# A change to a kernel

A Trainium2 kernel in raw Bass. Each change is traced through the code before it is run; then its result is given, and at the end why.

## The inputs

From the reference program:

~~~python
kernel_name = 'mk_early_fusion_d1_tok_img768_r4_2a2ab4'
~~~

The reference program's inputs, by name, type and shape:

~~~text
x: float32 [32, 3, 96, 96]
txt: float32 [32, 128, 192]
L0_tok_ln1_g: float32 [768]
L0_tok_ln1_b: float32 [768]
L0_tok_W_lin: float32 [768, 192]
L0_tok_b_lin: float32 [192]
L0_tok_ln2_g: float32 [192]
L0_tok_ln2_b: float32 [192]
L0_tok_pos_embedding: float32 [1, 37, 192]
L0_tok_cls_token: float32 [1, 1, 192]
L0_attn_Wq: float32 [192, 192]
L0_attn_bq: float32 [192]
L0_attn_Wk: float32 [192, 192]
L0_attn_bk: float32 [192]
L0_attn_Wv: float32 [192, 192]
L0_attn_bv: float32 [192]
L0_ffn_ln1_g: float32 [192]
L0_ffn_ln1_b: float32 [192]
L0_ffn_in_w: float32 [576, 192]
L0_ffn_in_b: float32 [576]
L0_ffn_out_w: float32 [192, 192]
L0_ffn_out_b: float32 [192]
L0_ffn_mlp_w1: float32 [192, 768]
L0_ffn_mlp_b1: float32 [768]
L0_ffn_mlp_w2: float32 [768, 192]
L0_ffn_mlp_b2: float32 [192]
L0_ffn_ln2_g: float32 [192]
L0_ffn_ln2_b: float32 [192]
L0_ffn_gate_w: float32 [4, 192]
L0_ffn_gate_b: float32 [4]
L0_ffn_exp_w1: float32 [4, 192, 768]
L0_ffn_exp_b1: float32 [4, 768]
L0_ffn_exp_w2: float32 [4, 768, 192]
L0_ffn_exp_b2: float32 [4, 192]
~~~

## The kernel

This version passes the check below. Parts that the changes do not touch are left out, as marked.

~~~python
from contextlib import ExitStack
import numpy as np
import concourse.bass as bass
from concourse import mybir
F32 = mybir.dt.float32
F32R = mybir.dt.float32r
ALU = mybir.AluOpType
ACT = mybir.ActivationFunctionType
AX_X = mybir.AxisListType.X
I32 = mybir.dt.int32
P = 128
B = 32
# ... lines 13 to 15 left out
S = NIMG + NTXT
# ... lines 17 to 19 left out
HID = 768
NH = 12
HD = D // NH
NE = 4
NF = NE + 1
PAIRS = B // 2
KP = PD // P
KH = HID // P
# ... lines 28 to 30 left out
TB = 120
TG = 4
GT = TB * TG
GROUPS = B * S // GT
ROWS = B * S
assert GROUPS * GT == ROWS
TOPK = 2
RC = D + NE + 1
XBUF = 3
EARLY_GROUPS = GROUPS - 4
EARLY = -(-(EARLY_GROUPS * GT * TOPK - NE * (GT - 1)) // GT)
TILES = (ROWS * TOPK) // GT + NE - 1
# ... lines 43 to 61 left out
class Steps:
# ... lines 63 to 66 left out
    def link(self, ins):
        self.k += 1
        ins.then_inc(self.sem, 1)
        self.eng.wait_ge(self.sem, self.base + self.k)
    def link_aggregate(self, ins, pad):
        self.link(ins)
        self.eng.memset(pad, 0.0)
def build_program(nc, a, out):
    ctx = ExitStack()
    def sem(name):
        return ctx.enter_context(nc.semaphore(name))
# ... lines 78 to 83 left out
    PS = ctx.enter_context(nc.psum_tensor("PS", [P, 8, 512], F32))
    ident = sb(ctx, "ident", [P, P])
    eps_half = sb(ctx, "minus_half", [P, 8])
    pad = sb(ctx, "pad", [P, 1])
    euler = sb(ctx, "euler", [TB, TG, NE])
    b1c = sb(ctx, "b1c", [P, NF, KH])
    g2c = sb(ctx, "g2c", [P, 2])
    b2c = sb(ctx, "b2c", [P, 2])
    gwf = sb(ctx, "gwf", [P, 2, NE])
# ... lines 93 to 134 left out
    mx = sb(one, "mx", [P, 6, 6])
# ... lines 136 to 144 left out
        at = 0
# ... lines 146 to 159 left out
    rw1 = sb(one, "rw1", [P, NF, 2, HID])
    rw2 = sb(one, "rw2", [P, NF, KH, D])
    rb2 = sb(one, "rb2", [1, NF, D])
# ... lines 163 to 173 left out
    w2r = sb(two, "w2r", [P, NF, KH, 2 * D], F32R)
    b2r = sb(two, "b2r", [P, NF, D], F32R)
# ... lines 176 to 182 left out
    lg = sb(two, "lg", [TB, TG, NE])
# ... lines 184 to 191 left out
    den = sb(two, "den", [TB, TG])
    flag = sb(two, "flag", [TB, 4])
    nth = sb(two, "nth", [TB, TOPK])
    region = sb(two, "region", [TB, NE])
    carry = sb(two, "carry", [TB, NE])
    pos = sb(two, "pos", [TB, TG, NE])
# ... lines 198 to 200 left out
    tile_i = sb(two, "tile_i", [TB, TILES])
    tile_rows = sb(two, "tile_rows", [TB, TILES])
# ... lines 203 to 210 left out
    passed = sb(two, "passed", [TB, TILES, NE - 1])
    chosen = sb(two, "chosen", [TB, TILES, NE])
    tile_expert = sb(two, "tile_expert", [TB, TILES])
    tile_start = sb(two, "tile_start", [TB, TILES])
    one_hot = sb(two, "one_hot", [TB, TILES, NE])
    plan = sb(two, "plan", [TB, 2, TILES], I32)
    cs4 = sb(two, "cs4", [TB, TG, NE])
    cs = sb(two, "cs", [TB, TILES, TG])
    ids = sb(two, "ids", [TB, TILES, TG], I32)
# ... lines 220 to 222 left out
    ZF = sb(two, "ZF", [P, 2, GT])
    earlier_f = ZF[0:TB, 0, 0:TB]
    HH = sb(two, "HH", [TB, TG, D])
    X2 = sb(two, "X2", [TB, TG, D])
    X = sb(two, "X", [TB, XBUF, TG, D])
    GF = sb(two, "GF", [P, 3, GT])
    GH0 = sb(two, "GH0", [P, KH, GT], F32R)
    GL0 = sb(two, "GL0", [P, KH, GT], F32R)
    R = sb(two, "R", [TB, 2, TG, RC])
    GH1 = sb(two, "GH1", [P, KH, GT], F32R)
    GL1 = sb(two, "GL1", [P, KH, GT], F32R)
    GH, GL = (GH0, GH1), (GL0, GL1)
# ... lines 235 to 245 left out
    dve_step = sem("dve_step")
    pool_step = sem("pool_step")
# ... lines 248 to 289 left out
    raw_in = [sem(f"raw_in{f}") for f in range(NF)]
# ... lines 291 to 294 left out
    w2lo_ready = sem("w2lo_ready")
# ... lines 296 to 301 left out
    actT_ready = sem("actT_ready")
# ... lines 303 to 305 left out
    ldiff_ready = sem("ldiff_ready")
    lexp_ready = sem("lexp_ready")
    sel_ready = sem("sel_ready")
    prefix_ps = sem("prefix_ps")
    prefix_read_done = sem("prefix_read_done")
# ... lines 311 to 313 left out
    gelu_ready = sem("gelu_ready")
    high_ready = sem("high_ready")
    hid_ready = sem("hid_ready")
    down_ps = sem("down_ps")
    down_read = sem("down_read")
# ... lines 319 to 340 left out
    HALF = (range(KH // 2), range(KH // 2, KH))
    def xbuf(i):
        return (i + 1) % 2
# ... lines 344 to 349 left out
    def _(sp):
# ... lines 351 to 379 left out
        def load_raw(f):
            s = raw_in[f]
            w1 = a["mlp_w1"] if f == 0 else a["exp_w1"][f - 1]
            w2 = a["mlp_w2"] if f == 0 else a["exp_w2"][f - 1]
            sp.dma_start(rw1[:, f, 0, :], w1[0:P, :]).then_inc(s, 16)
            for r in range(2):
                sp.dma_start(rw1[64 * r:64 * r + 64, f, 1, :], w1[P:D, :]).then_inc(s, 16)
            sp.dma_start(rw2[:, f, :, :], w2.rearrange("(k p) d -> p k d", p=P)).then_inc(s, 16)
        vec(b1c[:, 0, :], a["mlp_b1"])
        vec(b1c[:, 1:NF, :], a["exp_b1"])
# ... lines 390 to 394 left out
        vec(rb2[0:1, 1:NF, :], a["exp_b2"].rearrange("(o e) d -> o e d", o=1))
        vec(gwf[:, 0, :], a["gate_wT"][0:P, :])
        for r in range(2):
            vec(gwf[64 * r:64 * r + 64, 1, :], a["gate_wT"][P:D, :])
        vec(gbb[:, :], bc(a["gate_b"], P))
        for f in range(NF):
# ... lines 401 to 428 left out
        def step(n):
            if n + XBUF < GROUPS:
                sp.wait_ge(var2_ready, n + 1)
                load_x(n + XBUF)
            sp.wait_ge(acc_init, n + 1)
            sp.dma_start(rows(out, n), HH[:, :, :]).then_inc(base_stored, 16)
            sp.wait_ge(base_stored, 16 * n + 16)
            if n + 1 < GROUPS:
                load_hh(n + 1)
        load_hh(0)
        for f in range(1, NF):
            sp.wait_ge(w1lo_ready, f + 1)
            sp.dma_start(w1d[f - 1], w1_parts(f).rearrange("p a h -> p (a h)").bitcast(F32)).then_inc(w1_stored, 16)
        for n in range(GROUPS - 2):
            step(n)
# ... lines 444 to 456 left out
        lists_ready(EARLY_GROUPS, 1)
# ... lines 458 to 460 left out
        for n in range(GROUPS - 2, GROUPS):
            step(n)
        for i in range(2, TILES):
# ... lines 464 to 468 left out
            sp.wait_ge(up_ps, (GROUPS + i - 1) * KH)
            load_w1(i, i % 2)
        for w in range(2):
            sp.wait_ge(added[w], 16 * TG * ((TILES + 1 - w) // 2))
        assert nvec[0] == NVEC, nvec
    @block.gpsimd
    def _(pool):
        nc.gpsimd.memset(XP[:, :], 0.0).then_inc(zeroed, 1)
        nc.gpsimd.memset(ow[0:64, 1, :], 0.0)
        nc.gpsimd.memset(ident[:, :], 0.0).then_inc(ident_ready, 1)
        pool.wait_ge(ident_ready, 1)
        nc.gpsimd.affine_select(out=ident[:, :], in_=ident[:, :], compare_op=ALU.not_equal, fill=1.0, base=0,
                                pattern=[[-1, P]], channel_multiplier=1).then_inc(ident_ready, 1)
        nc.gpsimd.memset(eps_half[:, :], -0.5).then_inc(pool_step, 1)
        nc.gpsimd.memset(XA[:, :, D:DA], 1.0).then_inc(pool_step, 1)
        nc.gpsimd.iota(head_at[:, :], [[-HD, 4]], base=64, channel_multiplier=1).then_inc(pool_step, 1)
        nc.gpsimd.memset(image_of[:, :], 0.0)
        nc.gpsimd.memset(PX[:, :, :, S:NTXT + 64], 0.0).then_inc(pool_step, 1)
# ... lines 487 to 494 left out
        last.then_inc(pool_step, 1)
        pool.wait_ge(pool_step, 5)
# ... lines 497 to 505 left out
        def pre(j, x1_before):
# ... lines 507 to 516 left out
            for t in range(3):
                last = nc.gpsimd.tensor_tensor(UB[:, t, :], U[:, t, :], ob[:, :], ALU.add)
# ... lines 519 to 524 left out
        nc.gpsimd.memset(tri[:, :, :], 1.0).then_inc(pool_step, 1)
        pool.wait_ge(pool_step, 6)
        nc.gpsimd.affine_select(out=tri[:, :, :], in_=tri[:, :, :], compare_op=ALU.is_gt, fill=0.0, base=0,
                                pattern=[[1, NE], [-1, NE]], channel_multiplier=0).then_inc(pool_step, 1)
        nc.gpsimd.memset(earlier_f[:, :], 1.0).then_inc(pool_step, 1)
        pool.wait_ge(pool_step, 8)
        nc.gpsimd.affine_select(out=earlier_f[:, :], in_=earlier_f[:, :], compare_op=ALU.is_gt, fill=0.0, base=0,
                                pattern=[[1, TB]], channel_multiplier=-1).then_inc(pool_step, 1)
        pool.wait_ge(pool_step, 9)
        nc.gpsimd.memset(ZF[64:P, 1, :], 0.0).then_inc(pool_step, 1)
        pool.wait_ge(pool_step, 10)
        for e in range(NE):
            nc.gpsimd.memset(region[:, e:e + 1], float(e * REGION))
            nc.gpsimd.memset(carry[:, e:e + 1], float(e * REGION))
# ... lines 539 to 541 left out
        nc.gpsimd.iota(plan[:, 0, :], [[1, TILES]], base=0, channel_multiplier=0)
        nc.gpsimd.iota(plan[:, 1, :], [[GT, TILES]], base=0, channel_multiplier=0).then_inc(pool_step, 1)
        def acc(n):
            pool.wait_ge(hh_in, n * 16 + 16)
            nc.gpsimd.tensor_tensor(HH[:, :, :], X2[:, :, :], HH[:, :, :], ALU.add).then_inc(acc_init, 1)
        def lexp(n):
            pool.wait_ge(ldiff_ready, n + 1)
            nc.gpsimd.tensor_tensor(lex[:, :, :], euler[:, :, :], ldf[:, :, :], ALU.pow).then_inc(lexp_ready, 1)
        def scatter(n, at):
            pool.wait_ge(dest_ready, n + 1)
            for t in range(TG):
                for k in range(TOPK):
# ... lines 554 to 571 stand in the diff
                if i == 0 and t == 0:
                    pool.wait_ge(base_stored, 16 * GROUPS)
                if i > 0 and t == 0:
                    pool.wait_ge(added[(i - 1) % 2], 16 * TG * ((i - 1) // 2 + 1))
# ... lines 576 to 582 stand in the diff
            add_tile(i)
    @block.scalar
    def _(act):
        def copy(dst, src, scale=1.0):
            return nc.scalar.activation(dst, src, ACT.Copy, scale=scale)
        act.wait_ge(setup_ps, 1)
# ... lines 589 to 617 left out
        def lin_mat(j, step):
            dst, w = ((GS, DA), (T1, D), (PM, D))[step]
            for b in range(2):
                act.wait_ge(lin_mat_ps, j * 6 + 2 * step + b + 1)
# ... lines 622 to 690 left out
        nc.scalar.activation(ones[:, :], ident[:, 0:TB], ACT.Copy, scale=0.0, bias=1.0).then_inc(phase_done, 1)
# ... lines 692 to 696 left out
        def gate_input(n):
            act.wait_ge(zfT_ps, n + 1)
            for k in range(2):
                last = scaled(k, ZF[0:KD[k], k, :])
            last.then_inc(zf_ready, 1)
        def row_high(i):
            at = xbuf(i)
            act.wait_ge(actT_ps, GROUPS + i + 1)
            act.wait_ge(actT_ready, GROUPS + i)
            for k, high in ((0, XH[:, at, :]), (1, XS[0:64, at, :])):
                scaled(k, ZF[0:KD[k], k, :])
                last = scaled(k, high)
            last.then_inc(actT_hi, 1)
        def gelu(base, m, bias):
            act.wait_ge(up_ps, base + m + 1)
            act.wait_ge(hid_ready, base + m + 1)
            nc.scalar.activation(GF[:, m % 3, :], PS[:, 2 + m % 2, 0:GT], ACT.Gelu, bias=bias, scale=1.0).then_inc(gelu_ready, 1)
        def mlp_gelus(n, ms):
            for m in ms:
                gelu(n * KH, m, b1c[:, 0, m:m + 1])
# ... lines 717 to 731 stand in the diff
        for n in range(GROUPS):
            step(n, n % 2)
        def turn(i):
            base = (GROUPS + i + 1) * KH
            if i + 1 in (0, EARLY):
                act.wait_ge(plan_ready, 1 if i < 0 else 2)
# ... lines 738 to 748 stand in the diff
    @block.vector
    def _(dve):
        steps = Steps(dve_step, dve)
        tt, ts, cp = nc.vector.tensor_tensor, nc.vector.tensor_scalar, nc.vector.tensor_copy
        stt = nc.vector.scalar_tensor_tensor
        dve.wait_ge(pool_step, 5)
        steps.link(ts(head_at[:, :], head_at[:, :], 63, None, ALU.bitwise_and))
        steps.link(ts(own[:, :], head_at[:, :], HD, None, ALU.is_lt))
        dve.wait_ge(const_in, NCONST * 16)
        cp(lnp_rep[:, :, :], lnp_b[:, :].unsqueeze(2).to_broadcast([P, KP, P]))
        cp(fb_rep[:, 0, :], fb[:, 0:1].to_broadcast([P, P]))
        cp(fb_rep[0:64, 1, :], fb[0:64, 1:2].to_broadcast([64, P])).then_inc(setup_dve, 1)
        tt(b2m[:, :], b2m[:, :], clsb[:, :], ALU.add)
        dve.wait_ge(setup_ps, 3)
        tt(lin_bias[:, :], lin_bias[:, :], PS[:, 2, 0:D], ALU.add)
        tt(qkb[:, :], qkb[:, :], PS[:, 3, 0:3], ALU.add)
        tt(vb[:, :], vb[:, :], PS[:, 4, 0:D], ALU.add).then_inc(setup_dve, 1)
        for k in range(KP):
            ts(wlin[:, k, :], wlin[:, k, :], lnp_g[:, k:k + 1], None, ALU.mult)
        for k in range(2):
            for to, w in ((wqkr, wqk[:, k, :, :]), (wvr, wv[:, k, :])):
                steps.link(ts(to[:, 2 * k], w, fg[:, k:k + 1], None, ALU.mult))
                stt(to[:, 2 * k + 1], w, fg[:, k:k + 1], to[:, 2 * k].bitcast(F32), ALU.mult, ALU.subtract)
        dve.wait_ge(setup_ps, 5)
        steps.link(tt(ob[:, :], ob[:, :], PS[:, 6, 0:D], ALU.add))
        dve.wait_ge(pool_step, 5)
        ts(qb[:, 0:4], own[:, :], qkb[:, 0:1], None, ALU.mult)
        ts(qb[:, 4:6], own[:, 0:2], qkb[:, 2:3], None, ALU.mult)
        nc.vector.memset(K[:, 1, :], 0.0)
        nc.vector.memset(mx[:, 0, 0:1], 0.0).then_inc(h1_stored, 1)
        nc.vector.memset(mx[:, 0, 1:2], 0.0).then_inc(x1_stored, 1)
        nc.vector.memset(mx[:, 0, 2:3], 0.0).then_inc(attn_const_ready, 1)
        setup_steps = steps.k
        def stats(j, k, src, n, wide=False):
            for t in range(2 if wide else n):
                last = nc.vector.bn_stats(st[:, k - 1, t, :], src(t))
            steps.link_aggregate(last, pad[:, 0:1])
# ... lines 786 to 788 left out
            ts(ve[:, k - 1, 0:n], mv[:, k - 1, 0:n, 1], EPS, None, ALU.add).then_inc(var_ready, 1)
        def normed(j, k, src, dst, n):
            dve.wait_ge(rstd_ready, j * 5 + k)
            for t in range(n):
                last = ts(dst(t), src(t), mv[:, k - 1, t, 0:1], rs[:, k - 1, t:t + 1], ALU.subtract, ALU.mult)
# ... lines 794 to 799 left out
        def token_stats(j):
            dve.wait_ge(tok_ps, j + 1)
            steps.link(tt(Y[:, :], PS[:, 6, 0:D], lin_bias[:, :], ALU.add))
            stats(j, 2, lambda t: Y[:, :], 1)
        def tokens(j):
            dve.wait_ge(rstd_ready, j * 5 + 2)
            steps.link(stt(Y2[:, :], Y[:, :], mv[:, 1, 0, 0:1], g2m[:, :], ALU.subtract, ALU.mult))
            steps.link(stt(H[:, 2, :], Y2[:, :], rs[:, 1, 0:1], b2m[:, :], ALU.mult, ALU.add))
# ... lines 808 to 811 left out
        def lin_out(j):
            dve.wait_ge(lin_ps, j + 1)
            dve.wait_ge(h1_stored, j * 48 + 1)
            tt(H1[:, 0:2, :], PS[:, 6, 0:2 * D].rearrange("p (t d) -> p t d", t=2), H[:, 0:2, :], ALU.add)
            tt(H1[:, 2, :], PS[:, 7, 0:D], H[:, 2, :], ALU.add).then_inc(h1_ready, 1)
# ... lines 817 to 830 left out
        def values(j):
            dve.wait_ge(v_ps, j + 1)
            cp(VX[:, 0, :, :, 0:HD], PS[:, 6, 0:2 * D].rearrange("p (b h e) -> p b h e", b=2, h=NH))
            for half in range(2):
                dst = VX[64 * half:64 * half + NIMG, 1, :, :, 0:HD].rearrange("p b (g s r) e -> p (b g) s r e", s=2, r=2)[:, :, half]
                src = PS[0:NIMG, 7, 0:2 * D].rearrange("p (g s f) -> p g s f", g=6, s=2)[:, :, half, :]
                last = cp(dst, src.rearrange("p g (r e) -> p g r e", r=2))
            last.then_inc(v_ready, 1)
        def maxima(i, u):
            dve.wait_ge(score_ps, i * 6 + u + 1)
            src = PS[:, 2 * (u % 2):2 * (u % 2) + 2, 0:3 * S].rearrange("p a (s k) -> p a s k", s=3)
            steps.link(nc.vector.tensor_reduce(mx[:, u, :].rearrange("p (a s) -> p a s", a=2), src, AX_X, ALU.max))
            ts(nb[:, u, :], mx[:, u, :], -HEAD_SCALE, None, ALU.mult).then_inc(max_ready, 1)
        def probsT(i, *gs):
            for g in gs:
                dve.wait_ge(probT_ps, i * 18 + g + 1)
                cp(*probT_views(g)).then_inc(probT_dve_ready, 1)
        def keys(j, m):
            dve.wait_ge(qk_ps, j * 3 + (0, 3, 2)[m])
            for src, to in (((slice(0, P), K[:, 0, :]),), ((slice(32, 64), K[0:32, 1, :]), (slice(96, P), K[64:96, 1, :])))[m - 1]:
                last = tt(to, PS[src, qk_bank(m), 0:2 * D], qkb[src, m:m + 1].to_broadcast([src.stop - src.start, 2 * D]), ALU.add)
            last.then_inc(k_ready, 1)
        def contextsT(i):
            dve.wait_ge(ctxT_ps, i * 2 + 2)
            src = PS[:, 1, 0:2 * D].rearrange("p (b q) -> p b q", b=2)
            cp(CT[:, 2, 0:2 * P].rearrange("p (b q) -> p b q", b=2), src[:, :, 0:P])
            cp(CT[:, 2, 2 * P:3 * P].rearrange("p (b q) -> p b q", b=2), src[:, :, P:D]).then_inc(ctxT2_ready, 1)
# ... lines 858 to 864 left out
        def normedT(i):
            dve.wait_ge(cnT_ps, i + 1)
            cp(CNT[:, 0, :], PS[:, 0, 0:3 * P])
            cp(CNT[:, 1, :], PS[:, 1, 0:3 * P]).then_inc(cnT_ready, 1)
        def x1_out(i):
# ... lines 870 to 872 left out
            tt(X1[:, 0:2, :], PS[:, 3, 0:2 * D].rearrange("p (t d) -> p t d", t=2), UB[:, 0:2, :], ALU.add)
            tt(X1[:, 2, :], PS[:, 4, 0:D], UB[:, 2, :], ALU.add).then_inc(x1_ready, 1)
        def w1_low(f):
            dve.wait_ge(w1hi_ready, f + 1)
            for k in range(2):
                last = tt(w1_parts(f)[:, 2 * k + 1, :], rw1[:, f, k, :], w1_parts(f)[:, 2 * k, :].bitcast(F32), ALU.subtract)
            last.then_inc(w1lo_ready, 1)
        def w2_low(f):
            dve.wait_ge(w2hi_ready, f + 1)
            tt(w2r[:, f, :, D:2 * D], rw2[:, f, :, :], w2r[:, f, :, 0:D].bitcast(F32), ALU.subtract).then_inc(w2lo_ready, 1)
        def body(i, j):
# ... lines 884 to 898 left out
            pre or w1_low(0)
# ... lines 900 to 902 left out
            pre or w1_low(1)
# ... lines 904 to 911 left out
            pre or w1_low(2)
# ... lines 913 to 917 left out
            pre or w1_low(3)
            core and x1_out(i)
        body(None, 0)
        before = steps.base + steps.k
# ... lines 922 to 924 left out
            body(i, i + 1)
            assert steps.k == N_STEPS, steps.k
        steps.at(before + (PAIRS - 1) * N_STEPS)
        body(PAIRS - 1, None)
        steps.at(steps.base + steps.k)
        def token_low(n, at):
# ... lines 931 to 936 stand in the diff
        steps.link(nc.vector.memset(b2r[:, :, :].bitcast(F32), 0.0))
        dve.wait_ge(vec_in, NVEC * 16)
        steps.link(cp(b2r[0:1, :, :], rb2[:, :, :]))
        tt(b2r[32:33, :, :], rb2[:, :, :], b2r[0:1, :, :].bitcast(F32), ALU.subtract)
        w2_low(0)
        dve.wait_ge(pool_step, 11)
# ... lines 943 to 951 stand in the diff
            tt(XL[:, at, :], ZF[:, 0, :], XH[:, at, :].bitcast(F32), ALU.subtract)
            tt(XS[64:P, at, :], ZF[0:64, 1, :], XS[0:64, at, :].bitcast(F32), ALU.subtract).then_inc(actT_ready, 1)
        def mlp_hidden(n, ms):
            for m in ms:
                dve.wait_ge(high_ready, n * KH + m + 1)
                tt(GL[0][:, m, :], GF[:, m % 3, :], GH[0][:, m, :].bitcast(F32), ALU.subtract).then_inc(hid_ready, 1)
        def row_hidden(i, at, ms):
            base = (GROUPS + i) * KH
            for m in ms:
# ... lines 961 to 967 stand in the diff
                dve.wait_ge(acc_init, n)
            else:
# ... lines 970 to 984 stand in the diff
            for t in range(TG):
# ... lines 986 to 994 stand in the diff
            lj = lg[:, :, :].unsqueeze(2).to_broadcast([TB, TG, NE, NE])
            le = lg[:, :, :].unsqueeze(3).to_broadcast([TB, TG, NE, NE])
            tt(gtm[:, :, :, :], lj, le, ALU.is_gt)
            steps.link(tt(eqm[:, :, :, :], lj, le, ALU.is_equal))
            steps.link(tt(eqm[:, :, :, :], eqm[:, :, :, :],
                          tri[0:TB, :, :].unsqueeze(1).to_broadcast([TB, TG, NE, NE]), ALU.mult))
            steps.link(tt(gtm[:, :, :, :], gtm[:, :, :, :], eqm[:, :, :, :], ALU.add))
            steps.link(nc.vector.tensor_reduce(rank[:, :, :], gtm[:, :, :, :], AX_X, ALU.add))
# ... lines 1003 to 1008 stand in the diff
            steps.link(nc.vector.reciprocal(den[:, :], den[:, :]))
# ... lines 1010 to 1019 stand in the diff
            cp(dest[:, at, :, :], dest_f[:, :, :]).then_inc(dest_ready, 1)
        def row_meta(i, at, q):
            dve.wait_ge(rows_in[at], 16 * q + 16)
            steps.link(tt(cs4[:, :, :], RT[:, at, :, D:D + NE], one_hot[:, i, :].unsqueeze(1).to_broadcast([TB, TG, NE]), ALU.mult))
            nc.vector.tensor_reduce(cs[:, i, :], cs4[:, :, :], AX_X, ALU.add)
            cp(ids[:, i, :], RT[:, at, :, D + NE].bitcast(I32)).then_inc(meta_ready, 1)
        def running_sum(counts):
            steps.link(tt(ahead_m[:, :, :], tri[0:TB, :, :], counts[:, :].unsqueeze(1).to_broadcast([TB, NE, NE]), ALU.mult))
            steps.link(nc.vector.tensor_reduce(ahead[:, :], ahead_m[:, :, :], AX_X, ALU.add))
        def tiles_of_lists(comparison, from_tile):
            steps.link(tt(jump[:, :], carry[:, :], region[:, :], ALU.subtract))
            steps.link(tt(ntile_gt[:, :, :], jump[:, :].unsqueeze(2).to_broadcast([TB, NE, GROUPS]),
                          tile_rows[:, from_tile:from_tile + GROUPS].unsqueeze(1).to_broadcast([TB, NE, GROUPS]), comparison))
        def assign(lo, n):
            steps.link(stt(jump[:, :], ntile[:, :], float(GT), region[:, :], ALU.mult, ALU.add))
            steps.link(tt(passed[:, 0:n, :], tile_i[:, 0:n].unsqueeze(2).to_broadcast([TB, n, NE - 1]),
                          ahead[:, 1:NE].unsqueeze(1).to_broadcast([TB, n, NE - 1]), ALU.is_ge))
            steps.link(nc.vector.tensor_reduce(tile_expert[:, 0:n], passed[:, 0:n, :], AX_X, ALU.add))
            cp(plan[:, 0, lo:lo + n], tile_expert[:, 0:n])
# ... lines 1039 to 1041 left out
            steps.link(nc.vector.tensor_reduce(tile_start[:, 0:n], chosen[:, 0:n, :], AX_X, ALU.add))
            steps.link(tt(tile_start[:, 0:n], tile_start[:, 0:n], tile_rows[:, 0:n], ALU.add))
            ts(plan[:, 1, lo:lo + n], tile_start[:, 0:n], float(LIST_ROWS - GT), None, ALU.min).then_inc(plan_ready, 1)
        def plan_early():
            tiles_of_lists(ALU.is_ge, 1)
            steps.link(nc.vector.tensor_reduce(full[:, :], ntile_gt[:, :, :], AX_X, ALU.add))
            running_sum(full)
            steps.link(ts(ntile[:, :], ahead[:, :], -1.0, None, ALU.mult))
            steps.link(ts(taken[:, :], ntile[:, :], float(EARLY), 0.0, ALU.add, ALU.max))
            tt(taken[:, :], taken[:, :], full[:, :], ALU.min)
            assign(0, EARLY)
        def plan_late():
            tiles_of_lists(ALU.is_gt, 0)
            steps.link(nc.vector.tensor_reduce(ntile[:, :], ntile_gt[:, :, :], AX_X, ALU.add))
            steps.link(tt(full[:, :], ntile[:, :], taken[:, :], ALU.subtract))
# ... lines 1057 to 1123 stand in the diff
        def mm(o, l, r, start=True, stop=True):
            return nc.tensor.matmul(o, l, r, start=start, stop=stop)
        def tr(o, x, rows=P):
            return nc.tensor.transpose(o, x, ident[0:rows, 0:rows])
        pe.wait_ge(const_in, NCONST * 16)
        pe.wait_ge(ident_ready, 2)
        for m in range(2):
            for k in range(2):
                last = mm(PS[0:KA[m], 0, m * DA:(m + 1) * DA], wka[0:KD[k], k, P * m:P * m + KA[m]], wqa[0:KD[k], k, :], k == 0, k == 1)
        last.then_inc(setup_ps, 1)
        pe.wait_ge(setup_dve, 1)
        for k in range(KP):
            last = mm(PS[:, 2, 0:D], lnp_rep[:, k, :], wlin[:, k, :], k == 0, k == KP - 1)
        last.then_inc(setup_ps, 1)
        for m in range(3):
            for k in range(2):
                mm(PS[:, 3, m:m + 1], wqk[0:KD[k], k, m, :], fb[0:KD[k], k:k + 1], k == 0, k == 1)
        for k in range(2):
            last = mm(PS[:, 4, 0:D], fb_rep[0:KD[k], k, :], wv[0:KD[k], k, :], k == 0, k == 1)
# ... lines 1143 to 1147 left out
        for k in range(2):
            last = mm(PS[:, 6, 0:D], vbT[:, k, :], ow[:, k, :], k == 0, k == 1)
# ... lines 1150 to 1159 left out
        def scores(i, u):
# ... lines 1161 to 1167 left out
            for c in range(3):
                for half in range(2):
# ... lines 1170 to 1172 left out
                    for at, key, n in ((0, 0, S),) if half == 0 else ((0, P, NIMG), (NIMG, 0, NTXT)):
                        if t < 2:
                            last = mm(PS[:, bank, col + at:col + at + n], q[:, D * t:D * t + P], k[:, D * t + key:D * t + key + n])
                        else:
                            for b in range(2):
                                last = mm(PS[64 * b:64 * b + 64, bank, col + at:col + at + n], q[:, D * b + P:D * b + D],
# ... lines 1179 to 1200 left out
        def patch_tokens(j):
            pe.wait_ge(xnT_ready, j + 1)
            for k in range(KP):
                last = mm(PS[:, 6, 0:D], XNT[:, k, :], wlin[:, k, :], k == 0, k == KP - 1)
# ... lines 1205 to 1208 left out
        def lin_gram(j):
            pe.wait_ge(xaT_ready, j + 1)
            pe.wait_ge(xm_ready, j + 1)
            for b in range(2):
                for m in range(2):
                    o = PS[0:KA[m], 6 + b, m * DA:(m + 1) * DA]
                    mm(o, XA[:, b, P * m:P * m + KA[m]], XA[:, b, :], True, False)
                    last = mm(o, XM[:, b, P * m:P * m + KA[m]], XM[:, b, :], False, True)
                last.then_inc(lin_mat_ps, 1)
        def lin_product(j, step):
            for b in range(2):
                pe.wait_ge(lin_mat_ready, j * 6 + 2 * step + b + 1)
                for m in range(2):
                    for k in range(2):
                        l = (GS[0:KA[k], b, k, P * m:P * m + KA[m]], AT[0:KA[k], k, P * m:P * m + KA[m]])[step]
                        r = (wva[0:KA[k], k, :], T1[0:KA[k], b, k, :])[step]
                        last = mm(PS[0:KA[m], 6 + b, m * D:(m + 1) * D], l, r, k == 0, k == 1)
                last.then_inc(lin_mat_ps, 1)
        def lin_tokens(j):
            for b in range(2):
                pe.wait_ge(lin_mat_ready, j * 6 + 5 + b)
                for k in range(2):
                    mm(PS[:, 6, b * D:(b + 1) * D], XAT[0:KA[k], k, b, 0:P], PM[0:KA[k], b, k, :], k == 0, k == 1)
            for b in range(2):
                for k in range(2):
                    last = mm(PS[64 * b:64 * b + 64, 7, 0:D], XAT[0:KA[k], k, b, P:D], PM[0:KA[k], b, k, :], k == 0, k == 1)
# ... lines 1235 to 1238 left out
        def split_product(o, ws, cols, weights_stay, first_of=None):
            zh, zl, zs = (cols(t) for t in (ZH, ZL, ZS))
            parts = ((ws[:, 0], zh), (ws[:, 1], zh), (ws[:, 0], zl), (ws[:, 2], zs), (ws[:, 3], zs))
            for n, (w, z) in enumerate(parts):
                if n == 2 and first_of is not None:
                    pe.wait_ge(zT_ready, first_of + 1)
                last = mm(o, *((w, z) if weights_stay else (z, w)), n == 0, n == 4)
            return last
        def queries_keys(j, ms):
            for m in ms:
# ... lines 1249 to 1259 left out
        def contexts_T(i, b):
# ... lines 1261 to 1264 left out
            for c in range(3):
# ... lines 1266 to 1270 left out
                for k in range(2):
                    for j in range(4):
                        half, r = j // 2, j % 2
                        last = mm(PS[32 * j:32 * j + 32, bank, col:col + D], VX[:, k, b, 4 * c + j, :],
# ... lines 1275 to 1289 left out
        def project(i):
            pe.wait_ge(cnT_ready, i + 1)
            for t in range(3):
                o = PS[:, 3, t * D:(t + 1) * D] if t < 2 else PS[:, 4, 0:D]
                for k in range(2):
                    last = mm(o, CNT[:, k, P * t:P * t + P], ow[:, k, :], k == 0, k == 1)
# ... lines 1296 to 1335 left out
            for t in range(TG):
                for k in range(2):
                    last = tr(PS[0:KD[k], k, TB * t:TB * t + TB], x[:, t, P * k:P * k + KD[k]], TB)
            last.then_inc(ps, 1)
        def tokens_in(n):
            pe.wait_ge(x_in[n % XBUF], 16 * (n // XBUF) + 16)
            transpose_group(X[:, n % XBUF, :, :], actT_ps)
# ... lines 1343 to 1351 stand in the diff
                mm(o, w(0, m), xl, False, False)
                mm(o, w(1, m), xh, False, False)
                mm(o, w(2, m), xs, False, False)
                mm(o, w(3, m), xs, False, True).then_inc(up_ps, 1)
        def down(s, gh, gl, w, bias, ts):
            for t in ts:
                bank = PS[0:TB, 4 + t, :]
                if t == 0:
                    pe.wait_ge(hid_ready, s * KH + KH + 3)
                pe.wait_ge(down_read, s * TG + t + 1)
                for k in range(KH):
# ... lines 1363 to 1381 stand in the diff
        mlp_w1 = lambda part, m: w1r[:, 0, part, P * m:P * m + P]
        mlp_w2 = lambda k, n: w2r[:, 0, k, 0:n]
        def gated_T(n, at):
            pe.wait_ge(z2_ready, n + 1)
            transpose_group(R[:, at, :, :], zfT_ps)
# ... lines 1387 to 1413 stand in the diff
        for n in range(GROUPS):
            step(n, n % 2)
        def turn(i):
            at, last = i % 2, GROUPS - 1
            if i + 1 < TILES:
# ... lines 1419 to 1437 stand in the diff
                if i == 0:
                    pe.wait_ge(plan_ready, 1)
                    pe.wait_ge(w2lo_ready, NF)
# ... lines 1441 to 1454 stand in the diff
_RENAMED = {
    "txt": "txt", "lnp_g": "L0_tok_ln1_g", "lnp_b": "L0_tok_ln1_b", "W_lin": "L0_tok_W_lin", "b_lin": "L0_tok_b_lin",
    "ln2_g": "L0_tok_ln2_g", "ln2_b": "L0_tok_ln2_b", "pos": "L0_tok_pos_embedding", "cls": "L0_tok_cls_token",
    "Wq": "L0_attn_Wq", "bq": "L0_attn_bq", "Wk": "L0_attn_Wk", "bk": "L0_attn_bk", "bv": "L0_attn_bv",
    "f1_g": "L0_ffn_ln1_g", "f1_b": "L0_ffn_ln1_b", "in_b": "L0_ffn_in_b", "out_b": "L0_ffn_out_b",
    "mlp_w1": "L0_ffn_mlp_w1", "mlp_b1": "L0_ffn_mlp_b1", "mlp_w2": "L0_ffn_mlp_w2", "mlp_b2": "L0_ffn_mlp_b2",
    "f2_g": "L0_ffn_ln2_g", "f2_b": "L0_ffn_ln2_b", "gate_b": "L0_ffn_gate_b",
# ... lines 1462 to 1464 left out
def attention_constants(np_, v):
# ... lines 1466 to 1471 left out
    for b in range(2):
        c["g2m"][64 * b + 1:64 * b + NIMG] = v["ln2_g"]
        c["b2m"][64 * b:64 * b + NIMG] = v["pos"][0, 0:NIMG]
# ... lines 1475 to 1481 left out
        for at in range(0, 128, n):
# ... lines 1483 to 1490 left out
def kernel(**inputs):
# ... lines 1492 to 1505 left out
    for name in ("lnp_g", "lnp_b", "W_lin", "b_lin", "ln2_g", "ln2_b", "pos", "cls", "Wq", "bq", "Wk", "bk", "bv", "f1_g", "f1_b",
# ... lines 1507 to 1516 left out
~~~

## The check

Each version is built for the chip and then run in the instruction-level simulator with its race detector on. The run must end, and the outputs must be finite and agree with the reference within bounds. A version can fail by a data race, a semaphore race, a deadlock, NaN or inf, wrong values, a read of memory that it has not written, or a refusal by the build. The simulator fills memory that was never written with NaN and refuses most reads of bytes that still belong to an earlier tile.

## Change 1, to the kernel above

~~~diff
--- before.py
+++ after.py
@@ -554,18 +554,16 @@
                     nc.gpsimd.indirect_dma_start(
                         listd[:, :], bass.IndirectOffsetOnAxis(ap=dest[:, at, t, k:k + 1], axis=0), R[:, at, t, :], None,
                         bounds_check=NE * REGION - 1, oob_is_err=False).then_inc(scattered[at], 16)
-        def step(n, at):
-            later = n > 0
-            if later:
-                lexp(n - 1)
+        def routed(n):
             pool.wait_ge(var2_ready, n + 1)
             nc.gpsimd.tensor_tensor(rs2[:, :], ve2[:, :], eps_half[0:TB, 0:TG], ALU.pow).then_inc(rstd2_ready, 1)
             acc(n)
-            if later:
-                scatter(n - 1, 1 - at)
+            if n > 0:
+                scatter(n - 1, (n - 1) % 2)
+            lexp(n)
         pool.wait_ge(filled, FILLED)
         for n in range(GROUPS):
-            step(n, n % 2)
+            routed(n)
         def add_tile(i):
             for t in range(TG):
                 pool.wait_ge(y_ready, i * TG + t + 1)
@@ -576,7 +574,6 @@
                 nc.gpsimd.indirect_dma_start(
                     out[:, :], bass.IndirectOffsetOnAxis(ap=ids[:, i, t:t + 1], axis=0), YO[:, i % 2, t, :], None,
                     bounds_check=ROWS + GT - 1, oob_is_err=True, compute_op=ALU.add).then_inc(added[i % 2], 16)
-        lexp(GROUPS - 1)
         add_tile(0)
         scatter(GROUPS - 1, (GROUPS - 1) % 2)
         for i in range(1, TILES):
@@ -717,15 +714,14 @@
                 act.wait_ge(gelu_ready, n * KH + m + 1 + 2)
                 copy(GH[0][:, m, :], GF[:, m % 3, :]).then_inc(high_ready, 1)
         def step(n, at):
-            mlp_gelus(n, HALF[0])
+            mlp_gelus(n, range(KH))
+            if n > 0:
+                gate_input(n - 1)
             if n + 1 < GROUPS:
                 token_high(n + 1, 1 - at)
             else:
                 row_high(0)
-            mlp_gelus(n, HALF[1])
-            if n > 0:
-                gate_input(n - 1)
-            else:
+            if n == 0:
                 w1_high(NF - 1)
                 for f in range(1, NF):
                     w2_high(f)
@@ -738,11 +734,11 @@
             e = act.value_load(plan[0:1, 0, i + 1:i + 2], min_val=0, max_val=NE - 1)
             for m in range(KH):
                 gelu(base, m, b1c[:, bass.ds(e + 1, 1), m:m + 1].rearrange("p a b -> p (a b)"))
-                if m == KH // 2 - 1 and i not in (0, 1) and i + 2 < TILES:
+                if m == KH // 2 - 1 and i < 0:
                     row_high(i + 2)
-            if i < 0:
-                gate_input(GROUPS - 1)
-            if i in (0, 1):
+                if m == KH // 2 - 1 and i == 0:
+                    gate_input(GROUPS - 1)
+            if i >= 0 and i + 2 < TILES:
                 row_high(i + 2)
         for i in range(-1, TILES - 1):
             turn(i)
@@ -931,6 +927,9 @@
             dve.wait_ge(actT_hi, n + 1)
             tt(XL[:, at, :], PS[:, 0, 0:GT], XH[:, at, :].bitcast(F32), ALU.subtract)
             tt(XS[64:P, at, :], PS[0:64, 1, 0:GT], XS[0:64, at, :].bitcast(F32), ALU.subtract).then_inc(actT_ready, 1)
+        nc.vector.memset(mx[:, 0, 0:1], 0.0).then_inc(hid_ready, 3)
+        nc.vector.memset(mx[:, 0, 1:2], 0.0).then_inc(gelu_ready, 2)
+        nc.vector.memset(mx[:, 0, 2:3], 0.0).then_inc(down_read, 4)
         cp(pad[:, :], ident[:, 0:1]).then_inc(phase_done, 1)
         token_low(0, 0)
         dve.wait_ge(phase_done, 3)
@@ -943,9 +942,6 @@
         cp(earlier[:, :], earlier_f[:, :])
         cp(tile_i[:, :], plan[:, 0, :])
         cp(tile_rows[:, :], plan[:, 1, :])
-        cp(den[:, 0:1], ident[0:TB, 0:1]).then_inc(hid_ready, 3)
-        cp(den[:, 1:2], ident[0:TB, 0:1]).then_inc(gelu_ready, 2)
-        cp(den[:, 2:3], ident[0:TB, 0:1]).then_inc(down_read, 4)
         def row_low(i):
             at = xbuf(i)
             dve.wait_ge(actT_hi, GROUPS + i + 1)
@@ -961,7 +957,7 @@
                 dve.wait_ge(gelu_ready, base + m + 1 + 2)
                 steps.link(cp(GH[at][:, m, :], GF[:, m % 3, :]))
                 tt(GL[at][:, m, :], GF[:, m % 3, :], GH[at][:, m, :].bitcast(F32), ALU.subtract).then_inc(hid_ready, 1)
-        def mlp_out(n, at):
+        def mlp_sum(n):
             for t in range(TG):
                 dve.wait_ge(down_ps, n * TG + t + 1)
             if n > 0:
@@ -970,15 +966,19 @@
                 dve.wait_ge(x1_stored, PAIRS * 48 + 1)
             steps.link(tt(X2[:, :, :], PS[0:TB, 4:8, 0:D], X[:, n % XBUF, :, :], ALU.add))
             steps.link(tt(X2[:, :, :], PS[0:TB, 4:8, D:2 * D], X2[:, :, :], ALU.add))
-            cp(den[:, 0:1], X2[:, 0, 0:1]).then_inc(down_read, 4)
-            for t in range(TG):
+            cp(flag[:, 0:1], X2[:, 0, 0:1]).then_inc(down_read, 4)
+        def mlp_stats(ts):
+            for t in ts:
                 last = nc.vector.bn_stats(st2[:, t, :], X2[:, t, :])
+            return last
+        def mlp_moments(last):
             steps.link_aggregate(last, pad[:, 0:1])
             for t in range(TG):
                 last = nc.vector.bn_aggr(mv2[:, t, :], st2[:, t, :])
             steps.link(last)
             ts(ve2[:, :], mv2[:, :, 1], EPS, None, ALU.add).then_inc(var2_ready, 1)
-        def x2_normed(n, at, q):
+        def x2_normed(n):
+            at, q = n % 2, n // 2
             dve.wait_ge(rstd2_ready, n + 1)
             if q > 0:
                 dve.wait_ge(scattered[at], 16 * TG * TOPK * q)
@@ -986,9 +986,9 @@
                 last = ts(R[:, at, t, 0:D], X2[:, t, :], mv2[:, t, 0:1], rs2[:, t:t + 1], ALU.subtract, ALU.mult)
             last.then_inc(z2_ready, 1)
             cp(R[:, at, :, D + NE].bitcast(I32), token_id[:, n, :])
-        def routing(n, at):
+        def routing(n):
             dve.wait_ge(gate_ps, n + 1)
-            steps.link(tt(lg[:, :, :], PS[0:TB, 0, GT:GT + TG * NE].rearrange("p (t e) -> p t e", t=TG),
+            steps.link(tt(lg[:, :, :], PS[0:TB, 2, GT:GT + TG * NE].rearrange("p (t e) -> p t e", t=TG),
                           gbb[0:TB, :].unsqueeze(1).to_broadcast([TB, TG, NE]), ALU.add))
             steps.link(nc.vector.tensor_reduce(top[:, :], lg[:, :, :], AX_X, ALU.max))
             tt(ldf[:, :, :], lg[:, :, :], top[:, :].unsqueeze(2).to_broadcast([TB, TG, NE]), ALU.subtract).then_inc(ldiff_ready, 1)
@@ -1003,6 +1003,8 @@
             ts(sel[:, :], rank[:, :, :].rearrange("p t e -> p (t e)"), float(TOPK), None, ALU.is_lt).then_inc(sel_ready, 1)
             tt(pick[:, :, :, :], rank[:, :, :].unsqueeze(2).to_broadcast([TB, TG, TOPK, NE]),
                nth[:, :].unsqueeze(1).unsqueeze(3).to_broadcast([TB, TG, TOPK, NE]), ALU.is_equal)
+        def weights(n):
+            at = n % 2
             dve.wait_ge(lexp_ready, n + 1)
             steps.link(stt(gex[:, :, :], rank[:, :, :], float(TOPK), lex[:, :, :], ALU.is_lt, ALU.mult))
             steps.link(nc.vector.tensor_reduce(den[:, :], gex[:, :, :], AX_X, ALU.add))
@@ -1010,10 +1012,11 @@
             tt(R[:, at, :, D:D + NE], gex[:, :, :], den[:, :].unsqueeze(2).to_broadcast([TB, TG, NE]), ALU.mult)
         def prefix_read(n):
             dve.wait_ge(prefix_ps, n + 1)
-            steps.link(tt(pos[:, :, :], PS[0:TB, 1, GT:GT + TG * NE].rearrange("p (t e) -> p t e", t=TG),
+            steps.link(tt(pos[:, :, :], PS[0:TB, 3, GT:GT + TG * NE].rearrange("p (t e) -> p t e", t=TG),
                           carry[:, :].unsqueeze(1).to_broadcast([TB, TG, NE]), ALU.add))
-            tt(carry[:, :], carry[:, :], PS[0:TB, 1, GT + TG * NE:GT + TG * NE + NE], ALU.add).then_inc(prefix_read_done, 1)
-        def positions(n, at):
+            tt(carry[:, :], carry[:, :], PS[0:TB, 3, GT + TG * NE:GT + TG * NE + NE], ALU.add).then_inc(prefix_read_done, 1)
+        def positions(n):
+            at = n % 2
             steps.link(tt(pick[:, :, :, :], pick[:, :, :, :],
                           pos[:, :, :].unsqueeze(2).to_broadcast([TB, TG, TOPK, NE]), ALU.mult))
             steps.link(nc.vector.tensor_reduce(dest_f[:, :, :], pick[:, :, :, :], AX_X, ALU.add))
@@ -1057,67 +1060,91 @@
             running_sum(full)
             steps.link(tt(ntile[:, :], taken[:, :], ahead[:, :], ALU.subtract))
             assign(EARLY, TILES - EARLY)
-        def step(n, at, q):
+        def step(n):
             later = n > 0
-            mlp_hidden(n, HALF[0])
+            if later:
+                mlp_sum(n - 1)
+                mlp_stats((0, 1))
+            mlp_hidden(n, (0,))
+            if later:
+                last = mlp_stats((2, 3))
+            mlp_hidden(n, (1,))
+            if later:
+                mlp_moments(last)
+            mlp_hidden(n, range(2, KH))
+            if later:
+                x2_normed(n - 1)
+            else:
+                w1_low(NF - 1)
+            if n > 1:
+                weights(n - 2)
+                positions(n - 2)
+            if n - 2 == EARLY_GROUPS - 1:
+                plan_early()
+            if 1 <= n < NF:
+                w2_low(n)
+            if later:
+                routing(n - 1)
             if n + 1 < GROUPS:
-                token_low(n + 1, 1 - at)
+                token_low(n + 1, (n + 1) % 2)
             else:
                 row_low(0)
                 row_meta(0, 0, 0)
             if later:
-                x2_normed(n - 1, 1 - at, q if at else q - 1)
-            mlp_hidden(n, HALF[1])
-            if later:
-                routing(n - 1, 1 - at)
                 prefix_read(n - 1)
-            else:
-                w1_low(NF - 1)
-            if 1 <= n < NF:
-                w2_low(n)
-            mlp_out(n, at)
-            if later:
-                positions(n - 1, 1 - at)
-            if n == EARLY_GROUPS:
-                plan_early()
         for n in range(GROUPS):
-            step(n, n % 2, n // 2)
-        def row_out(i, at, q):
+            step(n)
+        def row_out(i, ts_of):
+            at, q = i % 2, i // 2
             dve.wait_ge(meta_ready, i + 1)
             if q > 0:
                 dve.wait_ge(added[at], 16 * TG * q)
-            for t in range(TG):
+            for t in ts_of:
                 dve.wait_ge(down_ps, (GROUPS + i) * TG + t + 1)
                 w = cs[:, i, t:t + 1]
                 steps.link(ts(YO[:, at, t, :], PS[0:TB, 4 + t, 0:D], w, None, ALU.mult))
                 stt(YO[:, at, t, :], PS[0:TB, 4 + t, D:2 * D], w, YO[:, at, t, :], ALU.mult, ALU.add).then_inc(down_read, 1)
                 dve.wait_ge(down_read, (GROUPS + i + 1) * TG + t + 1)
                 cp(flag[:, t:t + 1], ident[0:TB, 0:1]).then_inc(y_ready, 1)
+        def rows_next(i):
+            if i < TILES:
+                row_low(i)
+                row_meta(i, i % 2, i // 2)
+        def turn_before_first():
+            n = GROUPS - 1
+            mlp_sum(n)
+            mlp_stats((0, 1))
+            row_hidden(0, 0, (0,))
+            last = mlp_stats((2, 3))
+            row_hidden(0, 0, (1,))
+            mlp_moments(last)
+            row_hidden(0, 0, (2, 3))
+            rows_next(1)
+            row_hidden(0, 0, (4, 5))
+            x2_normed(n)
+            weights(n - 1)
+            positions(n - 1)
+        def first_turn():
+            n = GROUPS - 1
+            row_hidden(1, 1, range(KH))
+            routing(n)
+            row_out(0, (0, 1))
+            rows_next(2)
+            prefix_read(n)
+            row_out(0, (2, 3))
+            weights(n)
+            positions(n)
         def turn(i):
-            at, q = i % 2, i // 2
-            up_next, rows_next = i + 1 < TILES, i + 2 < TILES
-            if up_next:
-                row_hidden(i + 1, 1 - at, HALF[0])
-            if i < 0:
-                x2_normed(GROUPS - 1, (GROUPS - 1) % 2, (GROUPS - 1) // 2)
-            if i == 1:
-                prefix_read(GROUPS - 1)
-                positions(GROUPS - 1, (GROUPS - 1) % 2)
-            if rows_next and i not in (0, 1):
-                row_low(i + 2)
-                row_meta(i + 2, at, q + 1)
-            if up_next:
-                row_hidden(i + 1, 1 - at, HALF[1])
-            if i == 0:
-                routing(GROUPS - 1, (GROUPS - 1) % 2)
-            if i in (0, 1):
-                row_low(i + 2)
-                row_meta(i + 2, at, q + 1)
-            if i >= 0:
-                row_out(i, at, q)
+            if i + 1 < TILES:
+                row_hidden(i + 1, (i + 1) % 2, range(KH))
+            row_out(i, (0, 1))
+            rows_next(i + 2)
+            row_out(i, (2, 3))
             if i == 1:
                 plan_late()
-        for i in range(-1, TILES):
+        turn_before_first()
+        first_turn()
+        for i in range(1, TILES):
             turn(i)
     @block.tensor
     def _(pe):
@@ -1343,9 +1370,11 @@
         def rows_T(i):
             pe.wait_ge(rows_in[i % 2], 16 * (i // 2) + 16)
             transpose_group(RT[:, i % 2, :, :], actT_ps)
-        def up(s, at, w, ms):
+        def up(s, at, w, ms, routed=0):
             xh, xl, xs = XH[:, at, :], XL[:, at, :], XS[:, at, :]
             for m in ms:
+                if routed and m < 2:
+                    pe.wait_ge((ldiff_ready, prefix_read_done)[m], routed)
                 o = PS[:, 2 + m % 2, 0:GT]
                 pe.wait_ge(gelu_ready, s * KH + m + 1)
                 mm(o, w(0, m), xh, True, False)
@@ -1363,19 +1392,21 @@
                     mm(bank[:, 0:2 * D], gh[:, k, TB * t:TB * t + TB], w(k, 2 * D), k == 0, False)
                     mm(bank[:, 0:D], gl[:, k, TB * t:TB * t + TB], w(k, D), False, False)
                 mm(bank[:, 0:D], ones[:, :], bias, False, True).then_inc(down_ps, 1)
-        def gate(n):
+        def gate(n, s):
             pe.wait_ge(zf_ready, n + 1)
+            pe.wait_ge(gelu_ready, s * KH + KH - 1 + 2)
             for t in range(TG):
                 for k in range(2):
-                    last = mm(PS[0:TB, 0, GT + NE * t:GT + NE * t + NE], ZF[:, k, TB * t:TB * t + TB], gwf[:, k, :], k == 0, k == 1)
+                    last = mm(PS[0:TB, 2, GT + NE * t:GT + NE * t + NE], ZF[:, k, TB * t:TB * t + TB], gwf[:, k, :], k == 0, k == 1)
             last.then_inc(gate_ps, 1)
-        def prefix(n):
+        def prefix(n, s):
             pe.wait_ge(sel_ready, n + 1)
-            o, w = PS[0:TB, 1, GT:GT + TG * NE], TG * NE
+            pe.wait_ge(gelu_ready, s * KH + KH + 2)
+            o, w = PS[0:TB, 3, GT:GT + TG * NE], TG * NE
             mm(o, earlier[:, :], sel[:, :], True, False)
             for d in range(1, TG):
                 mm(o[:, NE * d:w], ones[0:TB, :], sel[:, 0:w - NE * d], False, d == TG - 1)
-            o = PS[0:TB, 1, GT + w:GT + w + NE]
+            o = PS[0:TB, 3, GT + w:GT + w + NE]
             for t in range(TG):
                 last = mm(o, ones[0:TB, :], sel[:, NE * t:NE * t + NE], t == 0, t == TG - 1)
             last.then_inc(prefix_ps, 1)
@@ -1387,27 +1418,24 @@
         def step(n, at):
             later = n > 0
             pe.wait_ge(actT_ready, n + 1)
-            up(n, at, mlp_w1, HALF[0])
-            if n > 1:
-                pe.wait_ge(prefix_read_done, n - 1)
+            up(n, at, mlp_w1, range(KH), max(n - 1, 0))
+            if n == 0:
+                pe.wait_ge(w2lo_ready, 1)
+                pe.wait_ge(pool_step, 11)
+            down(n, GH[0], GL[0], mlp_w2, b2r[:, 0, :], (0,))
+            if later:
+                gated_T(n - 1, 1 - at)
+            down(n, GH[0], GL[0], mlp_w2, b2r[:, 0, :], (1,))
+            if later:
+                gate(n - 1, n)
             if n + 1 < GROUPS:
                 tokens_in(n + 1)
             else:
                 rows_T(0)
-            up(n, at, mlp_w1, HALF[1])
-            if n == 0:
-                pe.wait_ge(w2lo_ready, 1)
-                pe.wait_ge(pool_step, 11)
+            down(n, GH[0], GL[0], mlp_w2, b2r[:, 0, :], (2,))
             if later:
-                pe.wait_ge(actT_ready, n + 2)
-                gated_T(n - 1, 1 - at)
-            down(n, GH[0], GL[0], mlp_w2, b2r[:, 0, :], range(1))
-            if later:
-                gate(n - 1)
-            down(n, GH[0], GL[0], mlp_w2, b2r[:, 0, :], range(1, TG - 1))
-            if later:
-                prefix(n - 1)
-            down(n, GH[0], GL[0], mlp_w2, b2r[:, 0, :], range(TG - 1, TG))
+                prefix(n - 1, n)
+            down(n, GH[0], GL[0], mlp_w2, b2r[:, 0, :], (3,))
         tokens_in(0)
         pe.wait_ge(phase_done, 3)
         pe.wait_ge(w1lo_ready, 1)
@@ -1419,19 +1447,12 @@
                 w1 = lambda part, m: w1r[:, 2 - at, part, P * m:P * m + P]
                 pe.wait_ge(w1_in[1 - at], 16 * ((i + 1) // 2) + 16)
                 pe.wait_ge(actT_ready, GROUPS + i + 2)
-                up(GROUPS + i + 1, xbuf(i + 1), w1, HALF[0])
+                up(GROUPS + i + 1, xbuf(i + 1), w1, HALF[0], (GROUPS - 1, 0, GROUPS)[i + 1] if i < 2 else 0)
+                if i < 0:
+                    rows_T(1)
                 if i == 0:
-                    gate(last)
-                if i == 1:
-                    prefix(last)
-                if i not in (0, 1) and i + 2 < TILES:
-                    if i < 0:
-                        pe.wait_ge(prefix_read_done, last)
-                    rows_T(i + 2)
+                    gated_T(last, last % 2)
                 up(GROUPS + i + 1, xbuf(i + 1), w1, HALF[1])
-                if i < 0:
-                    pe.wait_ge(actT_ready, GROUPS + 2)
-                    gated_T(last, last % 2)
             if i >= 0:
                 if i == EARLY:
                     pe.wait_ge(plan_ready, 2)
@@ -1441,14 +1462,18 @@
                 e = pe.value_load(plan[0:1, 0, i:i + 1], min_val=0, max_val=NE - 1)
                 w2 = lambda k, n: w2r[:, bass.ds(e + 1, 1), k, 0:n].rearrange("p o c -> p (o c)")
                 b2 = b2r[:, bass.ds(e + 1, 1), :].rearrange("p o c -> p (o c)")
-                down(GROUPS + i, GH[at], GL[at], w2, b2, range(TG // 2))
-                if i in (0, 1):
-                    if i == 0:
-                        pe.wait_ge(sel_ready, GROUPS)
-                    else:
-                        pe.wait_ge(prefix_read_done, GROUPS)
-                    rows_T(i + 2)
-                down(GROUPS + i, GH[at], GL[at], w2, b2, range(TG // 2, TG))
+                if i > 0:
+                    if i + 2 < TILES:
+                        rows_T(i + 2)
+                    down(GROUPS + i, GH[at], GL[at], w2, b2, range(TG))
+                else:
+                    down(GROUPS, GH[0], GL[0], w2, b2, (0,))
+                    gate(last, GROUPS + 1)
+                    down(GROUPS, GH[0], GL[0], w2, b2, (1,))
+                    rows_T(2)
+                    down(GROUPS, GH[0], GL[0], w2, b2, (2,))
+                    prefix(last, GROUPS + 1)
+                    down(GROUPS, GH[0], GL[0], w2, b2, (3,))
         for i in range(-1, TILES):
             turn(i)
     ctx.close()
~~~

### Trace

1. The hunks in order.
- Pool: `step` becomes `routed(n)`, ordered rs2, acc(n), scatter(n-1), lexp(n). The loose `lexp(GROUPS - 1)` goes.
- ACT step: all six gelus, then gate_input(n-1), then token_high or row_high(0).
- ACT turn: row_high and gate_input(last) move.
- DVE: the initial increments of hid_ready 3, gelu_ready 2 and down_read 4 move earlier, onto memsets of `mx`.
- DVE: mlp_out splits into mlp_sum, mlp_stats and mlp_moments. The down_read copy now writes `flag`.
- DVE: routing reads PSUM bank 2 and prefix_read bank 3, in place of 0 and 1. `weights` is split out and runs later.
- DVE: step, row_out and turn are restructured, with new `turn_before_first` and `first_turn`.
- PE: `up` gains `routed` waits. gate and prefix write banks 2 and 3 after gelu_ready waits. step and turn are reordered.

2. Pool and DVE order. Does `routed(n)` close a cycle? In DVE step n+1 the order is mlp_moments (var2_ready n+1), x2_normed(n), positions(n-1), routing(n). Pool takes var2, rs2, acc(n), scatter(n-1) on dest_ready n, then lexp(n) on ldiff_ready n+1: the same order. x2_normed(n) needs scatter(n-2), issued in routed(n-1). weights(n-1) needs lexp(n-1), also in routed(n-1), whose ldiff came in step n. There is no cycle.

3. Does the delayed work lose its buffers? At step n, weights(n-2) reads `rank` and `lex`, and positions(n-2) reads `pick` and `pos`. routing(n-1) rewrites `rank` and `pick` afterwards, and prefix_read(n-1) rewrites `pos` at the end. lexp(n-1) waits for the ldiff of routing(n-1), which follows weights(n-2). These hold. plan_early moves to n = EARLY_GROUPS + 1, after positions and before that step's prefix_read, so `carry` still covers exactly EARLY_GROUPS groups.

4. Bank 2. gate(n-1, n) waits `gelu_ready, s * KH + KH - 1 + 2`. The initial 2 plus n*KH plus gelus 0 to KH-2 gives that value, so the last even m has been read when KH is 6. The next `up` with m = 0 waits ldiff_ready n at step n+1. The `lg` read of bank 2 is linked before that increment. Bank 2 is closed.

5. Bank 3. prefix waits s*KH + KH + 2, meaning every gelu of the step. The next `up` with m = 1 waits prefix_read_done. For the tail, the tuple `(GROUPS - 1, 0, GROUPS)[i + 1]` gives GROUPS-1 at i = -1, matching step GROUPS-1's routing(GROUPS-2). It gives 0 at i = 0, where nothing is pending, and GROUPS at i = 1, after first_turn's routing and prefix_read. Bank 3 holds as well.

6. Banks 0 and 1. gated_T(n-1) follows the step's `actT_ready, n + 1`, so token_low(n) has read them. tokens_in(n+1) follows gate(n-1), which waits zf_ready n, so ACT has read the gated transpose. In turn 0, gated_T(last) follows actT_ready GROUPS+2, and rows_T(2) follows gate(last). All are ordered.

7. Tail deadlock. In turn 0 the PE runs up, gated_T, up, down 0, gate, down 1, rows_T(2), down 2, prefix, down 3. DVE runs row_hidden(1), routing, row_out(0,1), rows_next(2), prefix_read, row_out(2,3), weights, positions. Pool does lexp(last) before add_tile(0) and scatter(last) after it; add_tile(0) needs y_ready 4, which does not need that scatter. ACT reaches row_high(2) after its gelus. No cycle appears.

8. The `mx` memsets. The tensor belongs to the `one` stack and the memsets come before DVE's phase_done increment. Whether another tensor lies over those bytes and is already written depends on lines left out, so this stays undecided. The increments themselves come before any PE `up`, which follows `phase_done, 3`.

9. The deferred link. `mlp_moments(last)` calls `steps.link_aggregate(last, ...)`, and `link` does `self.k += 1`, `ins.then_inc(self.sem, 1)`, `wait_ge(self.sem, self.base + self.k)`. The increment is attached to an instruction issued earlier, while k is counted only now. Does any other link stand between? In `step(n)` the code between is `mlp_hidden(n, (1,))`, which holds gelu/high waits and a `tt` with hid_ready, and no `steps.link`. So the loop is right at n = 1, in the middle and at the last trip.

10. The same question for `turn_before_first`: 
`last = mlp_stats((2, 3))`
`row_hidden(0, 0, (1,))`
`mlp_moments(last)`.
row_hidden does contain a link: `steps.link(cp(GH[at][:, m, :], GF[:, m % 3, :]))`, followed by `tt(GL[at][:, m, :], GF..., GH[at][:, m, :]..., ALU.subtract)`. Let dve_step be V when row_hidden(0, 0, (0,)) is over.
- bn_stats of t = 3 carries the increment attached later, so at run time dve_step becomes V+1 when it completes.
- cp to GH0 for m = 1: k advances by one, its wait is for V+1, and its own increment takes the semaphore to V+2.
- The wait for V+1 is already met by bn_stats while cp may be in flight.
- tt then reads GH0[:, 1, :], which cp is writing, with nothing ordering the two.
- mlp_moments then waits V+2, which both increments together give, so later counts are correct again.

11. Could something else order cp before tt? Both run on DVE, and the only instruction between them is that wait. `gelu_ready` is waited before cp. The Trainium skill's VectorE page says the DRAIN does not make a same-engine read after write safe and that a semaphore is needed; the tail of the previous output was measured stale. The wait for V+1 is not that semaphore. It is an unordered read after write on SBUF, present on every schedule. The wait is not ambiguous between increments: bn_stats precedes cp on one in-order engine and always supplies V+1, so this is a data race more than a semaphore race.

12. Remaining places. row_hidden(0, 0, (0,)) comes before the marked bn_stats of (2, 3), and `mlp_stats((0, 1))` discards its result, so its link is exact. `first_turn` and `turn` hold no deferred link. row_out split in halves keeps down_read and y_ready counts per t. `flag` is touched only by DVE.

13. Weighing. The order across engines and the new PSUM placement hold by the printed waits. The certain fault is the off-by-one link in `turn_before_first`, where the early increment of bn_stats releases the wait meant for the copy into GH0[:, 1, :]. The overlay of `mx` is only a possibility, and of the same kind. The forecast is that the race detector reports the GH0 write against the subtraction's read.

Verdict before the run: it fails with a data race (chance of passing: 6 in 100).

### Result

The version failed with a data race.

~~~text
RaceCondition: Single-core race (core 0)
READ(GH0) without proper synchronization with prior op WRITE(GH0) which is DVE instruction #1962, but this READ is only synchronized with DVE instructions through #1961.
Prior Instruction I-5811 : DVE TensorCopy wait:S[gelu_ready]>=70 out=[dt.float32r@GH0_set+480:[[2880, 128], [1, 480]]] in=[dt.float32@GF_set+480:[[1440, 128], [1, 480]]]  update:S[dve_step]++1
Current Instruction I-5813 : DVE TensorTensor wait:S[dve_step]>=535 out=[dt.float32r@GL0_set+480:[[2880, 128], [1, 480]]] in=[dt.float32@GF_set+480:[[1440, 128], [1, 480]], dt.float32@GH0_set+480:[[2880, 128], [1, 480]]] op=AluOpType.subtract  update:S[hid_ready]++1
~~~

## Trying a fix

Step 10 found this: I-5811 is the copy into GH0[:, 1, :] (offset 480) and I-5813 the subtraction. Its wait, dve_step 535, is V+1, already supplied by the deferred bn_stats increment. The count must advance before that copy's link, so mlp_moments belongs ahead of row_hidden for m = 1.

~~~diff
--- before.py
+++ after.py
@@ -1117,7 +1117,6 @@
             row_hidden(0, 0, (0,))
             last = mlp_stats((2, 3))
-            row_hidden(0, 0, (1,))
             mlp_moments(last)
-            row_hidden(0, 0, (2, 3))
+            row_hidden(0, 0, (1, 2, 3))
             rows_next(1)
             row_hidden(0, 0, (4, 5))
~~~

The bn_stats increment is now counted and waited for before any copy into GH0[:, 1, :], so each copy's link waits for its own increment. The total of links stays the same, no buffer grows, and mlp_moments waits for nothing but its own engine, so no cycle arises. The printed loop holds no link inside its deferral. What remains is a fault in the restructured tail that the early stop hid; the printed waits there appear to close. Chance of passing: 85 in 100.

The patched version passed the check.

The run confirms that taking `mlp_moments(last)` ahead of the m = 1 copy cures the fault: the increment of `bn_stats` is counted before another link follows. It shows nothing of a chip, where the patched version was not run. Given up is the m = 1 hidden work between the statistics and the moments in `turn_before_first`. The loop in `step(n)` keeps its deferral, sound while `mlp_hidden` holds no link; no second printed place needs mending.

## Why change 1 failed

The deciding rule is the code's: `link` computes its wait from `k`, so increments on `dve_step` have to be counted in the order in which their instructions are issued. Before the change `link_aggregate` followed `bn_stats` directly, which kept that order. The VectorE page says DRAIN does not make a same-engine read after write safe, so a chip is exposed too; no run here shows wrong bytes on a chip for this full-width read.

The trace in hindsight. The forecast was right. Step 10 decided it, naming the exact pair of instructions. Step 11 correctly calls it a data race and not a semaphore race.

Step 9 is false in one detail: "which holds gelu/high waits". `mlp_hidden` waits only on `high_ready`; its conclusion, no link in between, stands.

Step 8 rested on left-out lines. The patched version keeps the `mx` memsets and passed, so that doubt is settled for the simulator only. Step 12's "`flag` is touched only by DVE" also reaches beyond the printed lines. The patched version likewise keeps the order across engines and the bank placement closed in steps 2 to 7.

To carry over. When a change lets an instruction be issued in one helper and its increment be attached and counted in a later one, check every call between the two for another increment on the same counter, at each call site separately: the loop here was clean and the tail was not.
